# Paired value products over nearly all trips, with value loads, first-batch projection steps and the P1 evacuation rescheduled to match

A Trainium2 kernel in Tile, reviewed for correctness before it was run.

## The reference

~~~python
import numpy as np
import jax
import jax.numpy as jnp
def _softmax(x, axis=-1):
    return jax.nn.softmax(x, axis=axis)
def _gelu(x):
    return jax.nn.gelu(x, approximate=True)
def _silu(x):
    return jax.nn.silu(x)
def _sigmoid(x):
    return jax.nn.sigmoid(x)
def _layernorm(x, axis=-1, eps=1e-05):
    m = jnp.mean(x, axis=axis, keepdims=True)
    v = jnp.var(x, axis=axis, keepdims=True)
    return (x - m) / jnp.sqrt(v + eps)
def _scatter_add(tgt, idx, src, axis=0):
    return tgt.at[idx].add(src)
def _segment_sum(src, seg, n):
    return jax.ops.segment_sum(src, seg, n)
kernel_name = 'mk_xattn_seq_d1_seqx_r4_d89dcf'
def setup_inputs(seed: int=0):
    np.random.seed(seed)
    _w = jnp.asarray
    def _rec_inputs():
        import jax
        import jax.numpy as jnp
        _rk = jax.random.key(seed)
        x = -0.000125 + 0.9999 * jax.random.normal(jax.random.fold_in(_rk, 1), (8, 256, 1024), jnp.float32)
        _lenS = 256 - jax.random.randint(jax.random.fold_in(_rk, 7), (8,), 0, max(1, 256 // 4) + 1, jnp.int32)
        _lenS2 = 256 - jax.random.randint(jax.random.fold_in(_rk, 8), (8,), 0, max(1, 256 // 4) + 1, jnp.int32)
        _ctx_4096P = jax.random.normal(jax.random.fold_in(_rk, 11), (8, 16, 1024), jnp.float32)
        _ctx_4096c = jax.random.dirichlet(jax.random.fold_in(_rk, 511), 0.3 * jnp.ones((16,), jnp.float32), (8, 256))
        _ctx_4096t = jnp.einsum('bsk,bkd->bsd', _ctx_4096c, _ctx_4096P)
        _ctx_4096t = _ctx_4096t * jax.lax.rsqrt(jnp.mean(jnp.square(_ctx_4096t)) + 1e-12) * 0.953939
        ctx_4096 = 0.000227908 + 0.99994 * (_ctx_4096t + 0.3 * jax.random.normal(jax.random.fold_in(_rk, 611), (8, 256, 1024), jnp.float32))
        _validS = jnp.arange(256)[None, :] < _lenS[:, None]
        _validS2 = jnp.arange(256)[None, :] < _lenS2[:, None]
        _causal = jnp.tril(jnp.ones((256, 256), dtype=bool))
        mask_BxS2_bf1 = jnp.ones((8, 256), dtype=bool)
        return (x, ctx_4096, mask_BxS2_bf1)
    x, ctx_4096, mask_BxS2_bf1 = _rec_inputs()
    def _L0_xattn_setup():
        import jax, jax.numpy as jnp
        import numpy as np
        HIDDEN = 1024
        HEADS = 32
        HEAD_DIM = HIDDEN // HEADS
        LN_EPS = 1e-05
        def _split_heads(x):
            B, S, _ = x.shape
            return x.reshape(B, S, HEADS, HEAD_DIM).transpose(0, 2, 1, 3)
        key = jax.random.key(seed)
        ks = jax.random.split(key, 7)
        B, S, SLOTS = (2, 1024, 128)
        hidden_states = jax.random.normal(ks[0], (B, S, HIDDEN), dtype=jnp.float32)
        memory_keys = jax.random.normal(ks[1], (B, SLOTS, HIDDEN), dtype=jnp.float32)
        memory_values = jax.random.normal(ks[2], (B, SLOTS, HIDDEN), dtype=jnp.float32)
        attention_mask = jnp.ones((B, SLOTS), dtype=jnp.bool_)
        Wq = jax.random.normal(ks[3], (HIDDEN, HIDDEN), dtype=jnp.float32) / np.sqrt(HIDDEN)
        Wout = jax.random.normal(ks[4], (HIDDEN, HIDDEN), dtype=jnp.float32) / np.sqrt(HIDDEN)
        ln_gamma = jnp.ones((HIDDEN,), dtype=jnp.float32)
        ln_beta = jnp.zeros((HIDDEN,), dtype=jnp.float32)
        return dict(hidden_states=hidden_states, memory_keys=memory_keys, memory_values=memory_values, attention_mask=attention_mask, Wq=Wq, Wout=Wout, ln_gamma=ln_gamma, ln_beta=ln_beta)
    _L0_xattn_all = _L0_xattn_setup()
    _L0_xattn_in = {k: v for k, v in _L0_xattn_all.items() if k in ('Wq', 'Wout', 'ln_gamma', 'ln_beta')}
    del _L0_xattn_all
    return {'x': x, 'ctx_4096': ctx_4096, 'mask_BxS2_bf1': mask_BxS2_bf1, 'L0_xattn_Wq': _L0_xattn_in['Wq'], 'L0_xattn_Wout': _L0_xattn_in['Wout'], 'L0_xattn_ln_gamma': _L0_xattn_in['ln_gamma'], 'L0_xattn_ln_beta': _L0_xattn_in['ln_beta']}
def reference(x, ctx_4096, mask_BxS2_bf1, L0_xattn_Wq, L0_xattn_Wout, L0_xattn_ln_gamma, L0_xattn_ln_beta):
    import jax
    import jax.numpy as jnp
    def _L0_xattn_ref(hidden_states, memory_keys, memory_values, attention_mask, Wq, Wout, ln_gamma, ln_beta):
        import jax, jax.numpy as jnp
        import numpy as np
        HIDDEN = 1024
        HEADS = 32
        HEAD_DIM = HIDDEN // HEADS
        LN_EPS = 1e-05
        def _split_heads(x):
            B, S, _ = x.shape
            return x.reshape(B, S, HEADS, HEAD_DIM).transpose(0, 2, 1, 3)
        residual = hidden_states
        mu = jnp.mean(hidden_states, axis=-1, keepdims=True)
        var = jnp.var(hidden_states, axis=-1, keepdims=True)
        x = (hidden_states - mu) * jax.lax.rsqrt(var + LN_EPS) * ln_gamma + ln_beta
        Q = _split_heads(x @ Wq.T)
        K = _split_heads(memory_keys)
        V = _split_heads(memory_values)
        scale = HEAD_DIM ** (-0.5)
        scores = jnp.einsum('bhsd,bhtd->bhst', Q, K) * scale
        mask = attention_mask[:, None, None, :]
        scores = jnp.where(mask, scores, -jnp.inf)
        probs = jax.nn.softmax(scores, axis=-1)
        attn = jnp.einsum('bhst,bhtd->bhsd', probs, V)
        B, _, S, _ = attn.shape
        attn = attn.transpose(0, 2, 1, 3).reshape(B, S, HIDDEN)
        out = attn @ Wout.T
        return residual + out
    x = _L0_xattn_ref(x, ctx_4096, ctx_4096, mask_BxS2_bf1, L0_xattn_Wq, L0_xattn_Wout, L0_xattn_ln_gamma, L0_xattn_ln_beta)
    return x
_drawn_inputs = setup_inputs
def setup_inputs(seed=0):
    import zlib
    import numpy as np
    out = dict(_drawn_inputs(seed))
    spreads = {'L0_xattn_ln_gamma': (1.0, 0.2), 'L0_xattn_ln_beta': (0.0, 0.362)}
    factors = {}
    for name, (base, spread) in spreads.items():
        noise = np.random.default_rng([zlib.crc32(name.encode()), seed]).standard_normal(out[name].shape)
        drawn = base * np.exp(spread * noise) if base else spread * noise
        out[name] = jnp.asarray(drawn.astype(out[name].dtype))
    for name, factor in factors.items():
        out[name] = (out[name] * factor).astype(out[name].dtype)
    return out
~~~

## The kernel before

This version passed the check below.

Parts that the change does not touch are left out, as marked.

~~~python
import math
PLAN = {'wq': [[7, 'T1', 0, 'P'], [7, 'T1', 1, 'P'], [10, 'T2', 0, 'P'], [10, 'T2', 1, 'P'], [14, 'T1', 2, 'V'],
        [14, 'T1', 3, 'V'], [15, 'T2', 2, 'P'], [16, 'T2', 3, 'P'], [17, 'T3', 0, 'P'], [17, 'T3', 1, 'P'],
        [18, 'T4', 0, 'P'], [18, 'T4', 1, 'P'], [19, 'T3', 2, 'P'], [19, 'T3', 3, 'P'], [20, 'T4', 2, 'P'],
        [20, 'T4', 3, 'P']],
 'wo': [[4, 5, 1, 'P'], [4, 5, 0, 'P'], [5, 4, 1, 'P'], [12, 3, 1, 'V'], [9, 4, 3, 'P'], [7, 5, 2, 'P'],
        [10, 6, 2, 'P'], [8, 5, 3, 'P'], [11, 6, 1, 'P'], [13, 3, 0, 'P'], [14, 3, 3, 'P'], [12, 3, 2, 'P'],
        [5, 4, 0, 'P'], [11, 6, 0, 'P'], [9, 4, 2, 'P'], [12, 6, 3, 'P']],
 'keeps': [[8, 'B11', 0], [12, 'B11', 1], [13, 'B21', 0], [14, 'B21', 1], [11, 'T1', 0], [16, 'T1', 1],
           [19, 'T3', 0], [21, 'T3', 1]],
 'scaled': [[40, 1, 'A'], [49, 2, 'A'], [6, 0, 'A'], [40, 2, 'A'], [22, 0, 'A'], [55, 3, 'A'], [25, 3, 'A'],
            [3, 3, 'A'], [39, 0, 'A'], [22, 2, 'A'], [38, 3, 'A'], [62, 2, 'A'], [62, 0, 'A'], [54, 3, 'A'],
            [53, 0, 'A'], [60, 3, 'A'], [11, 2, 'A'], [55, 2, 'A'], [57, 0, 'A'], [12, 3, 'A'],
            [56, 3, 'A'], [39, 3, 'A'], [56, 2, 'A'], [13, 3, 'A'], [15, 0, 'A'], [21, 2, 'A'],
            [13, 2, 'A'], [4, 3, 'A'], [45, 2, 'A'], [49, 3, 'A'], [4, 2, 'A'], [6, 2, 'A'], [50, 0, 'A'],
            [6, 3, 'A'], [23, 3, 'A'], [31, 2, 'A'], [15, 2, 'A'], [41, 2, 'A'], [35, 2, 'A'], [2, 3, 'A'],
            [48, 2, 'A'], [36, 2, 'A'], [14, 2, 'A'], [17, 2, 'A'], [29, 3, 'A'], [7, 3, 'A'], [9, 2, 'A'],
            [17, 0, 'A'], [46, 3, 'A'], [57, 1, 'A'], [16, 3, 'A'], [45, 3, 'A']],
 'folds': 'PPPPPPPP',
 'b2': {'loads': [0, 1],
        'stats': [2, 3],
        'norms': [2, 3],
        'trans': [4, 4],
        'moves': [4, 4, 4, 4, 5, 5, 5, 5, 5, 5, 6, 6, 6, 6, 6, 6]},
 'b3': {'loads': [4, 5],
        'stats': [6, 7],
        'norms': [7, 7],
        'trans': [8, 8],
        'moves': [8, 8, 8, 8, 9, 9, 9, 9, 9, 9, 10, 10, 10, 10, 10, 10]},
 'norm2': 'PA',
 'norm3': 'AA',
 'SPLIT': 2,
 'rings': {'B11': [-10, -8], 'B21': [-9, -7], 'T1': [-6, -4], 'T3': [-1, 2]},
 'pslots': [list(range(-6, 8)), [-7, -6, -5, -4, -3, -2, -1, 0, 2, 3, 4, 5, 6, 7]],
 'xsums': [{'S1': -4, 'S2': -3, 'S4': -2, 'S3': 2}, {'S1': -5, 'S2': -4, 'S4': -3, 'S3': 1}],
 'foldat': [1, 1, 3, 3, 4, 5, 6, 7],
 'st0': [0, 0, 0, 0, 7, 1, 0, 0, 0, 0, 4, 1, 0, 3, 2, 0, 0, 0, 0, 2, 0, 0, 4, 3, 0, 1, 0],
 'stg': [0, 0, 0, 0, 5, 1, 0, 2, 3, 0, 1, 1, 0, 3, 0, 0, 0, 2, 0, 2, 2, 0, 2, 2, 0, 2, 0],
 'even': {'loads': [-22, -21],
          'stats': [-20, -19],
          'norms': [-18, -17],
          'trans': [-17, -16],
          'moves': [-13, -13, -13, -13, -13, -13, -13, -13, -12, -12, -12, -12, -12, -12, -12, -12]},
 'odd': {'loads': [-15, -14],
         'stats': [-13, -12],
         'norms': [-12, -11],
         'trans': [-10, -10],
         'moves': [-9, -9, -9, -9, -9, -9, -8, -8, -8, -8, -8, -8, -7, -7, -7, -7]},
 'aside': [0, 2, 3, 4, 5],
 'woload': [[0, 0, 3], [3, 0, -1], [3, 1, 1], [2, 0, 2], [2, 1, 2], [0, 1, 0]],
 'n11': 'V',
 'ste': [0, 0, 4, 0, 1, 1, 0, 2, 3, 0, 1, 1, 0, 3, 0, 0, 0, 2, 0, 2, 2, 0, 2, 2, 0, 2, 0],
 'p1late': [0, 3, 2, 4, 5],
 'qp': {'out00': 2,
        'out01': 2,
        'out10': 2,
        'out11': 2,
        'r1_01': 2,
        'x1None': 2,
        'v22': 1,
        'x7_1None': 1,
        'x1_0None': 2,
        'v2': 1,
        'wo11': 2,
        'v%0': 1,
        'x7_0None': 2,
        'k60': 2,
        'v58': 1,
        'v60': 2,
        'x2_0None': 1,
        'r1_11': 2,
        'v%2': 1,
        'v%4': 1,
        'v%6': 1,
        'x1_1None': 2,
        'k56': 2,
        'v0': 2,
        'mv2_2': 2,
        'mv13': 2},
 'vearly': {'62': 'b', '60': 'z'},
 'rs': [0, 1, 1, 1],
 'rs0': [-1, -1, 2, 2],
 'bufs': {'ptp': 4, 'vp': 1, 'asp': 2},
 'vsplit': 8,
 'pairs': [11, 13, 15, 17, 19, 21, 23, 25, 27, 29, 31, 33, 35, 37, 39, 41, 43, 45, 47, 49, 51, 53, 55],
 'vlate': {'18': 'a',
           '22': 'a',
           '24': 'a',
           '38': 'a',
           '8': 'a',
           '20': 'a',
           '14': 'a',
           '40': 'a',
           '32': 'z',
           '10': 'a',
           '12': 'a',
           '16': 'a',
           '26': 'a',
           '28': 'b',
           '30': 'a',
           '34': 'a',
           '36': 'b',
           '42': 'a',
           '44': 'b',
           '46': 'a',
           '48': 'a',
           '50': 'a',
           '52': 'b',
           '54': 'a'},
 'vtail': 56,
 'vo': [4, 5, 6, 7],
 'again': [58, 59],
 'head': 1,
 'tail63': 1}
from contextlib import ExitStack
from functools import partial
import concourse.bass as bass
import concourse.tile as tile
from concourse import mybir
from concourse.bass import ds, ts
from concourse.masks import make_identity
from concourse._compat import with_exitstack
F32 = mybir.dt.float32
U8 = mybir.dt.uint8
AF = mybir.ActivationFunctionType
ALU = mybir.AluOpType
P = 128
HEADS = 32
LN_EPS = 1e-5
MASKED = 3.0e38
NO_SCORE = 1.0e38
@with_exitstack
def xattn_kernel(
    ctx: ExitStack,
    tc: tile.TileContext,
    x: bass.AP,
    kv: bass.AP,
    mask: bass.AP,
    wq_: bass.AP,
    woT: bass.AP,
    gamma: bass.AP,
    beta: bass.AP,
    out: bass.AP,
):
    nc = tc.nc
    B, S, D = x.shape
    T = mask.shape[2]
    HD = D // HEADS
    NC = D // P
    NQ = NC
    NH = P // HD
    NS = S // P
    NT = T // P
    NO = D // 512
    K = 32
    NA = P // K
    NI = T // (2 * K)
    assert NH == 4 and NS == 2 and NT == 2 and S == 256 and T == 256 and NA == 4
    NEG_SCALE = -1.0 / math.sqrt(HD)
    N = B * NQ
    const = ctx.enter_context(tc.tile_pool(name="const", bufs=1))
    xp = ctx.enter_context(tc.tile_pool(name="xp", bufs=2))
    rp = ctx.enter_context(tc.tile_pool(name="rp", bufs=PLAN.get('bufs',{}).get('rp',4)))
    lnp = ctx.enter_context(tc.tile_pool(name="lnp", bufs=2))
    kp = ctx.enter_context(tc.tile_pool(name="kp", bufs=2))
    vp = ctx.enter_context(tc.tile_pool(name="vp", bufs=PLAN.get('bufs',{}).get('vp',2)))
    atp = ctx.enter_context(tc.tile_pool(name="atp", bufs=3))
    ep = ctx.enter_context(tc.tile_pool(name="ep", bufs=PLAN.get('bufs',{}).get('ep',4)))
    ptp = ctx.enter_context(tc.tile_pool(name="ptp", bufs=PLAN.get('bufs',{}).get('ptp',3)))
    asp = ctx.enter_context(tc.tile_pool(name="asp", bufs=PLAN.get('bufs',{}).get('asp',3)))
    up = ctx.enter_context(tc.tile_pool(name="up", bufs=1))
    sm = ctx.enter_context(tc.tile_pool(name="sm", bufs=8))
    dram = ctx.enter_context(tc.tile_pool(name="dram", bufs=1, space=bass.MemoryType.DRAM))
    PS = bass.MemoryType.PSUM
    ps_s = ctx.enter_context(tc.tile_pool(name="ps_s", bufs=4, space=PS))
    ps_v = ctx.enter_context(tc.tile_pool(name="ps_v", bufs=2, space=PS))
    ps_q = ctx.enter_context(tc.tile_pool(name="ps_q", bufs=1, space=PS))
    ps_o = ctx.enter_context(tc.tile_pool(name="ps_o", bufs=1, space=PS))
    NK = D // P // 2
    ring = const.tile([P, NK, NK, P], F32, tag="ring", name="ring")
    ident = ring[:, 0, 0, :]
    make_identity(nc, ident)
    mhalf = const.tile([P, NS], F32, tag="mhalf", name="mhalf")
    nc.gpsimd.memset(mhalf, -0.5)
    ctx.enter_context(tc.manual_schedule())
    busy = ps_s.tile([P, P], F32, tag="sc", name="busy")
    for _ in range(32):
        nc.tensor.transpose(busy, ident, ident)
    xs, ks, vs, rs = {}, {}, {}, {}
    QP = PLAN.get('qp', {})
    at_end = []
    in_loop = []
    def issue(key, to, of):
        mode = QP.get(key, 0)
        if mode == 2 and key[0] == 'r' and key[:2] != 'ri':
            mode = 1
        if mode == 0 or not in_loop:
            nc.sync.dma_start(to, of)
        elif mode == 1:
            nc.gpsimd.dma_start(to, of)
        else:
            at_end.append(partial(nc.gpsimd.dma_start, to, of))
    def per(n):
        return f"{n}" if n < 24 or n >= 56 else f"%{n % 8}"
    def pb(b, first=4):
        return f"{b}_" if b < first or b == B - 1 else ""
    def load_x(b, s, h=None):
        if b not in xs:
            xs[b] = xp.tile([P, NS, D], F32, tag="x", name=f"x_{b}")
        cols = ds(0, D) if h is None else ts(h, 512)
        issue(f'x{pb(b)}{s}{h}', xs[b][:, s, cols], x[b, ts(s, P), cols])
    def load_k(n):
        b, g = divmod(n, NQ)
        ks[n] = kp.tile([P, 2, T], F32, tag="k", name=f"k_{n}")
        issue(
            f'k{per(n)}', ks[n], kv[b, g // 2, :, : 2 * T].rearrange("p (g t) -> p g t", g=2)
        )
    VSPLIT = PLAN.get('vsplit', 0)
    loaded, read = set(), set()
    VTAIL = PLAN.get('vtail', 0)
    VO = PLAN.get('vo', (0, 1, 2, 3))
    if VSPLIT:
        v_all = vp.tile([P, 2, NI, P], F32, tag="v", name="v_all")
    def load_v(n):
        b, g = divmod(n, NQ)
        assert n not in loaded, ('twice', n)
        if VSPLIT and not (VTAIL and n >= VTAIL):
# ... lines 228 to 236 left out
        else:
            vs[n] = vp.tile([P, 2, NI, P], F32, tag="v", name=f"v_{n}")
# ... lines 239 to 243 left out
    def load_res(b, s, h):
        rs[b, s, h] = rp.tile([P, 512], F32, tag="r", name=f"r_{b}_{s}_{h}")
        issue(f'r{pb(b, 2)}{s}{h}', rs[b, s, h], x[b, ts(s, P), ts(h, 512)])
    gam = const.tile([P, NC], F32, tag="gam", name="gam")
    bet = const.tile([P, NC], F32, tag="bet", name="bet")
    gs = const.tile([P, NC], F32, tag="gs", name="gs")
    turn = gs[:, :NK]
    qa = const.tile([P, NQ, S + 1], F32, tag="qa", name="qa")
    wq = const.tile([P, NC, NC, P], F32, tag="wq", name="wq")
    qlo = const.tile([P, NK, S], F32, tag="qlo", name="qlo")
    qhi = ring[:, 0:2].rearrange("p o (e c) q -> p (o e) (c q)", e=2)
    kept = {
        name: dram.tile([P, NK, NK * P], F32, tag=name, name=f"kept_{name}")
        for name in ("T1", "T3", "B11", "B21")
    }
    wo = const.tile([P, 7, NK, 512], F32, tag="wo", name="wo")
# ... lines 260 to 276 left out
    def load_mask(b):
        mk = sm.tile([P, 2, T], U8, tag="mk", name=f"mk_{b}", bufs=1)
# ... lines 279 to 299 left out
    WO_LOADS = PLAN.get('woload', [[B12, 0, -1], [B22, 0, -1], [B11, 0, -1], [B12, 1, -1], [B22, 1, -1], [B11, 1, -1]])
# ... lines 301 to 305 left out
    def ln_stats(b, s, parts=range(3), later=None):
        if s == 0 and 0 in parts:
            mvs[b] = sm.tile([P, NS, 2], F32, tag="mv", name=f"mv_{b}", bufs=2)
            rstds[b] = sm.tile([P, NS], F32, tag="rstd", name=f"rstd_{b}", bufs=2)
        if 0 in parts:
            sts[b, s] = sm.tile([P, 2, 6], F32, tag="st", name=f"st_{b}_{s}", bufs=2)
# ... lines 312 to 317 left out
        ve = sm.tile([P, 1], F32, tag="ve", name=f"ve_{b}_{s}", bufs=2)
# ... lines 319 to 325 left out
    def ln_norm(b, s, engine):
        if engine is nc.scalar:
            shift = sm.tile([P, 1], F32, tag="shift", name=f"shift_{b}_{s}", bufs=2)
# ... lines 329 to 340 left out
    xnT0 = lnp.tile([P, NC, S + 1], F32, tag="xnT", name="xnT_0")
    xnTs[0] = lambda c: xnT0[:, c, :]
    px0 = {}
    def transpose_x0(s):
        for g in range(2):
            px0[s, g] = ps_v.tile([P, NC // 2, P], F32, tag="pv", name=f"px0_{s}_{g}")
# ... lines 347 to 357 left out
    def first_q(s, chunks=range(NC)):
        if s == 0:
            pqs[0] = ps_q.tile([P, 512], F32, tag="pq", name="pq_0")
# ... lines 361 to 368 left out
    def transpose_x1(p):
        if p == 0:
            tile_ = lnp.tile([P, NC * (S + 1)], F32, tag="xnT", name="xnT_1")
            px1["to"] = tile_[:, : NC * S].rearrange("p (c t) -> p c t", c=NC)
            xnTs[1] = lambda c: px1["to"][:, c, :]
        pt = px1[p] = ps_v.tile([P, 2, S], F32, tag="pv", name=f"px1_{p}")
# ... lines 375 to 379 left out
    def blocks_x(b, s):
        if s == 0:
            xes[b] = xp.tile([P, NA, NC, NS, K], F32, tag="x", name=f"xe_{b}")
# ... lines 383 to 386 left out
    def move_x(b, part):
        if 0 in part:
            tile_ = lnp.tile([P, NC * (S + 1)], F32, tag="xnT", name=f"xnT_{b}")
# ... lines 390 to 398 left out
    def make_q(n, second=False, chunks=range(NC)):
        b, o = divmod(n, NQ)
        if chunks[0] == 0:
            if second:
                bank = ps_o.tile([P, 512], F32, tag="po", name=f"pq_{n}")
            else:
                bank = ps_q.tile([P, 512], F32, tag="pq", name=f"pq_{n}")
# ... lines 406 to 422 left out
    SPLIT = 2
    PRODUCTS_Q = (
# ... lines 425 to 427 left out
    FACTORS = {
# ... lines 429 to 431 left out
    W_AT = {"B11": (0, 0), "B21": (0, NK), "B12": (NK, 0), "B22": (NK, NK),
            "T2": (NK, 0), "T3": (0, 0), "T4": (0, NK)}
    X_AT = {"A11": (0, 0), "A12": (0, 1), "A21": (1, 0), "A22": (1, 1),
# ... lines 435 to 440 left out
    LOADED = {("B11", 0): 2, ("B21", 0): 0, ("B11", 1): 1, ("B21", 1): 2, ("T1", 0): 0, ("T1", 1): 1,
# ... lines 442 to 473 left out
    def query_product(b, p):
        name, half = PRODUCTS_Q[p]
        begins = name not in ("P2", "P4")
        if begins:
            pqs[b] = ps_q.tile([P, 2, S], F32, tag="pq", name=f"pq_{b}_{name}")
# ... lines 479 to 512 left out
    def mask_bias(b):
        mbs[b] = sm.tile([P, T], F32, tag="mb", name=f"mb_{b}", bufs=1)
        nc.vector.tensor_scalar(mbs[b], mks.pop(b), 1.0, -MASKED, ALU.subtract, ALU.mult)
    def scores(n, part=range(NS)):
        if 0 in part:
            scs[n] = [
                ps_s.tile([P, NS, T], F32, tag="sc", name=f"sc_{n}_{j}") for j in range(NH)
            ]
        for s in part:
            for j in range(NH):
# ... lines 523 to 526 left out
                )
    def softmax(*args):
        for _ in softmax_parts(*args):
            pass
    tails = []
    nexts = []
    SCALED_BY = {}
    ENGINES = {"P": nc.gpsimd, "A": nc.scalar, "V": nc.vector}
    for q, j, e in PLAN.get("scaled", [[q, 3, "A"] for q in range(6, 16)]):
        SCALED_BY[q, j] = ENGINES[e]
    def softmax_parts(n, copies=(), ahead=(), between=(), hooks={}, fill=()):
# ... lines 538 to 542 left out
        pT = pTs[n] = ptp.tile([P, 2, NI, NH, NS, K], F32, tag="pT", name=f"pT_{n}")
        pc = asp.tile([P, NI, NH, NS, K], F32, tag="pc", name=f"pc_{n}")
        es, mns, dens = {}, {}, {}
        def exps(j, part=range(NS)):
            if 0 in part:
                es[j] = ep.tile([P, NS, T], F32, tag="e", name=f"e_{n}_{j}")
                mns[j] = sm.tile([P, NS], F32, tag="mn", name=f"mn_{n}_{j}")
                dens[j] = sm.tile([P, NS], F32, tag="den", name=f"den_{n}_{j}")
# ... lines 551 to 560 left out
        def normalize(j):
# ... lines 562 to 564 left out
            rden = sm.tile([P, NS], F32, tag="rden", name=f"rden_{n}_{j}")
# ... lines 566 to 593 left out
        else:
            exps(0)
            while tails:
                tails.pop()()
            late = "p1" in hooks
            if not late:
                for done in list(pvs):
                    copy_at(done)
            exps(1)
            for hook in hooks.get("soon", ()):
                hook()
            exps(2)
            normalize(0)
            for hook in hooks.get("p1", ()):
                hook()
            exps(3)
# ... lines 610 to 612 left out
        if n <= NQ:
            for copy in copies:
                copy()
        for hook in hooks.get(0, ()):
            hook()
        normalize(1)
        fill_in()
        blocks(0)
        for hook in hooks.get(1, ()):
            hook()
        normalize(2)
# ... lines 624 to 670 left out
    def values_pair(n):
        both = [
            ps_v.tile([P, 2, 2, NS, K], F32, tag="pv", name=f"pv_{n}_{r}") for r in range(2)
# ... lines 674 to 676 left out
    def values(n, to=None):
        pvs[n] = to or [
            ps_v.tile([P, 2, NS, K], F32, tag="pv", name=f"pv_{n}_{r}") for r in range(2)
# ... lines 680 to 692 left out
    def copy_at(n):
        b, c = divmod(n, NQ)
        k, c = divmod(c, NK)
        if c == 0:
            ats[b, k] = atp.tile([P, NK, NS, NA, K], F32, tag="at", name=f"at_{b}_{k}")
# ... lines 698 to 701 left out
    PRODUCTS = (
# ... lines 703 to 706 left out
    STEPS = ((0, 0, 0), (4, 0, 3), (0, 1, 2), (0, 2, 2), (0, 2, 1), (0, 1, 2), (0, 0, 3), (0, 1, 2),
             (0, 2, 0))
    ENDS = ((0, 0, 2), (0, 0, 5), (0, 0, 5)) + ((0, 0, 4),) * 4 + ((0, 0, 0),)
    ENDS_TO = {2: (0, 0), 3: (0, 1), 4: (1, 1), 5: (1, 0), 6: (1, 1), 7: (0, 1)}
    def steps_of(b):
        if b == B - 2:
            return ENDS
        if b == 0:
            if 'st0' in PLAN:
                return tuple(tuple(PLAN['st0'][3 * i : 3 * i + 3]) for i in range(9))
            return STEPS[:1] + ((0, 6, 0), (0, 2, 0), (0, 4, 1), (0, 3, 1)) + STEPS[5:]
        if b in (2, 4):
# ... lines 719 to 729 left out
    def sum_at(b, name, c=slice(0, NK)):
        if name == "S2" and c.start == 0:
            s2s[b] = up.tile([P, NK, P], F32, tag="s2", name=f"s2_{b}")
# ... lines 733 to 740 left out
    def product_steps(b, steps):
        for step in steps:
# ... lines 743 to 746 left out
            if b == B - 2 and name in ("A12", "S2"):
                begins = name == "A12"
                if begins and c == 0:
                    po_q[0] = ps_q.tile([P, 512], F32, tag="pq", name=f"po_{b}_{name}")
                po = po_q[0] if begins else po
            elif b in P1_ASIDE and name == "A11":
                if c == 0:
                    p1_pos[b] = ps_q.tile([P, 512], F32, tag="pq", name=f"po_{b}_{name}")
                po = p1_pos[b]
            elif begins and c == 0:
                po = pos[b] = ps_o.tile([P, 512], F32, tag="po", name=f"po_{b}_{name}")
# ... lines 758 to 762 left out
    def keep_p1(b):
        p1s[b] = up.tile([P, 512], F32, tag="p1", name=f"p1_{b}")
        nc.scalar.copy(p1s[b], p1_pos.get(b) or pos[b])
    po_q, ends_kept = [None], {}
    def copy_po(b, i):
        if "tile" not in ends_kept:
            tile_ = lnp.tile([P, NC * (S + 1)], F32, tag="xnT", name="ends")
# ... lines 770 to 811 left out
    START = 3
# ... lines 813 to 821 left out
    PAIRED = range(SPLIT, B, 2)
# ... lines 823 to 857 left out
    WO_SUMS = PLAN.get("wo", [(3, T3, 0), (4, T3, 1), (5, T2, 0), (6, T2, 1), (7, T3, 2), (8, T3, 3), (8, T2, 2),
        (9, T2, 3), (10, T4, 0), (11, T4, 1),(11,T4, 2), (12, T4, 3), (12, T1, 0), (13, T1, 1),(13,T1, 2),
        (14, T1, 3)])
    WQ_SUMS = PLAN["wq"]
# ... lines 862 to 869 left out
    KEEPS = PLAN["keeps"]
    kept_at = {(name, half): n for n, name, half in KEEPS}
    RINGS = PLAN["rings"]
# ... lines 873 to 886 left out
        for which, pair, slot in WO_LOADS:
            assert pair != o // 2 or where_o[T2 if which == B11 else T3, o] > slot
        assert where_o[T3, o] >= 0 and where_o[T4, o] >= 3 + o // 2
    for table, first in ((steps_of(0), True), (steps_of(3), False)):
        t = [3 * i + p for i, row in enumerate(table) for p, k in enumerate(row) for _ in range(k)]
        assert len(t) == 28
        if not first or 0 in P1_ASIDE:
            assert t[3] <= 4 and t[4] >= 3 and t[7] >= 5 and t[7] <= 7 and t[0] >= 2
        for lo, hi, k in ((8, 10, 8), (11, 13, 12), (14, 19, 16), (20, 22, 20), (23, 25, 24)):
            assert lo <= t[k] and t[k + 3] <= hi, (t, k)
        if first:
            for k in range(28):
                which, c = PRODUCTS[k // 4][1], k % 4
                if (which, c) in where_o:
                    assert where_o[which, c] < NQ + t[k] // 3, (which, c)
    S3_SLOTS = [(b, NQ * b + {0: NQ, 1: NQ - 1}.get(b, NQ - 2)) for b in range(B)]
    FOLDS_AT = {}
    begun, ended = {q: -1 for q in range(START)}, {q: -1 for q in range(START)}
    for n in range(N):
        for q in new_qs[n]:
            begun[q] = ended[q] = n
        if n in halves:
            (begun if n % 2 else ended)[halves[n]] = n
    for o, n in enumerate(PLAN.get('foldat', range(NQ))):
        FOLDS_AT.setdefault(n, []).append(o)
        assert ended[o] <= n < begun[NQ + o] and n >= (-1 if o < START else 0), (o, n, ended[o], begun[NQ + o])
    away, rings = {n: [] for n in range(N)}, {n: [] for n in range(N)}
    for n, name, half in KEEPS:
        away[n].append(partial(keep_wq, name, half))
    for b in PAIRED[1:]:
        for name, slots in RINGS.items():
            for half, slot in enumerate(slots):
                rings[NQ * b + slot].append(partial(load_ring, b, name, half))
    ln_stats(0, 0)
    first_parts = (0, 1, 2) if PLAN.get('head') else (1, 2)
    if not PLAN.get('head'):
        ln_stats(0, 1, (0,))
    ln_norm(0, 0, nc.vector)
    ln_stats(0, 1, first_parts)
    transpose_x0(0)
    early, late = ((0, 1, 2, 6, 3, 7), (5, 4)) if PLAN.get('head') else ((0, 1, 2, 3, 6, 7), (4, 5))
    on_vector = (5, 6, 7) if PLAN.get('head') else (6, 7)
    for c in early + late:
        copy_x0(0, c, nc.vector if c in on_vector else nc.scalar)
    nc.gpsimd.tensor_copy(xnT0[:, :, S], bet)
    nc.gpsimd.tensor_scalar(gs, gam, NEG_SCALE, 1.0, ALU.mult, ALU.mult)
    ln_norm(0, 1, nc.vector)
    first_q(0, early + late)
    mask_bias(0)
    transpose_x0(1)
    scores(0, (0,))
    for c in range(NC):
        copy_x0(1, c, nc.scalar if c < NC // 2 else nc.vector)
    first = softmax_parts(0, (partial(copy_q, 1), partial(copy_q, 2)), (), (), {}, [
        partial(ln_stats, 1, 0), partial(ln_stats, 1, 1),
        partial(ln_norm, 1, 0, nc.vector),
    ])
    next(first)
    first_q(1)
    make_q(1, second=True, chunks=range(2))
    if 0 in FOLDS_AT.get(-1, ()):
        fold(0, ENGINES[PLAN.get('folds', 'PPPPPPPP')[0]])
    next(first)
    scores(0, (1,))
    make_q(1, second=True, chunks=range(2, NC))
    make_q(2)
    for _ in first:
        pass
    for o in FOLDS_AT.get(-1, ()):
        if o:
            fold(o, ENGINES[PLAN.get('folds', 'PPPPPPPP')[o]])
    ln_norm(1, 1, ENGINES[PLAN.get('n11','P')])
    V_EARLY = {int(k): v for k, v in PLAN.get('vearly', {}).items()}
    assert all((k % 2 == 0 or k < VSPLIT) and k >= 2 for k in V_EARLY)
    PAIRS = PLAN.get('pairs', [])
    assert all(p % 2 for p in PAIRS)
    P1_LATE = tuple(PLAN.get('p1late', ()))
    steps, evacuations = {}, {n: [] for n in range(N + 1)}
    for b in range(B - 1):
        done, ends = 0, b == B - 2
        for i, counts in enumerate(steps_of(b)):
            n = NQ * (b + 1) + i
            for place, k in enumerate(counts):
                steps.setdefault((n, place), []).append((b, range(done, done + k)))
                done += k
        for i, *what in (
            ((2, keep_p1), (3, take_po_q), *((i, copy_po, i) for i in range(3, 8))) if ends else
            ((1, keep_p1), *(((2, add_p1, 0, 0),) if b in P1_ASIDE and b not in P1_LATE else ()), (2, take if b in P1_LATE else store, 0, 0), (3, take, 0, 1), (4, take, 1, 1), (6, store, 1, 0),
             (7, store, 1, 1), (8, store, 0, 1))
        ):
            evacuations[NQ * (b + 1) + i].append((what[0], b, *what[1:]))
    def project_steps(n, place):
        for one in steps.get((n, place), ()):
            product_steps(*one)
    AGAIN = PLAN.get('again', (N - 4, N - 4))
    in_loop.append(True)
    for n in range(N):
        b, i = divmod(n - NQ, NQ)
        new_q = new_qs[n]
        between = []
        if n % 2 == 0 and n + 4 < N:
            between.append(partial(load_k, n + 4))
        V_LATE = PLAN.get('vlate', {})
        ahead = [partial(load_v, n)] if n > 1 and (n % 2 == 0 or n < VSPLIT) and n not in V_EARLY and str(n) not in V_LATE else []
        if V_LATE.get(str(n - 1)) == 'a':
            ahead.append(partial(load_v, n - 1))
        if V_LATE.get(str(n - 1)) == 'b':
            between.append(partial(load_v, n - 1))
        if n + 1 in V_EARLY and V_EARLY[n + 1] == "a":
            ahead.append(partial(load_v, n + 1))
        if n + 1 in V_EARLY and V_EARLY[n + 1] == "b":
            between.append(partial(load_v, n + 1))
        between += rings[n]
        if b >= 0:
            if b == B - 2 and i - 1 in (5, 6):
                between.append(partial(send, b, *ENDS_TO[i - 1]))
            if i == 3 and b in P1_LATE:
                between.append(partial(send, b, 0, 0))
        for row, slot in enumerate(PLAN.get('rs0' if n < 2 * NQ - 3 else 'rs', (0, 1, 2, 3))):
            one, late = divmod(n - NQ - slot, NQ)
            if late == 0 and 0 <= one < B - 1 and (one == 0) == (n < 2 * NQ - 3):
                between.append(partial(load_res, one, *((0, 0), (0, 1), (1, 1), (1, 0))[row]))
        between += [partial(load_x, *args) for args in loads[n]]
        between += [partial(load_mask, one) for one in masks[n]]
        for which, pair, slot in WO_LOADS:
            if n == slot:
                between.append(partial(load_wo, which, pair))
        if n in (3, 4):
            between.append(partial(load_wo, B21, n - 3))
        for s in range(NS):
            if n == AGAIN[s]:
                if s == 0:
                    again = xp.tile([P, NS, D], F32, tag="x", name="x_again")
                between.append(partial(issue, f'again{s}', again[:, s, :], x[B - 1, ts(s, P), :]))
        if V_LATE.get(str(n - 1)) == 'z':
            between.append(partial(load_v, n - 1))
        if n + 1 in V_EARLY and V_EARLY[n + 1] == "z":
            between.append(partial(load_v, n + 1))
        if n + 1 < N:
            scores(n + 1)
        project_steps(n, 0)
        hooks, now, behind = {}, [], []
        for what, one, *args in evacuations[n]:
            if one == B - 2:
                now.append(partial(what, one, *args))
            else:
                place = 0 if i in (3, 4, 6) or i < 3 and what is not add_p1 else "soon" if i == 2 else 1
                if one in (2, 4) and what is keep_p1:
                    place = "soon"
                if one not in P1_ASIDE and i in (1, 2):
                    place = "p1" if what is keep_p1 else "soon"
                hooks.setdefault(place, []).append(partial(what, one, *args))
        if n in PAIRS:
            values_pair(n - 3)
        elif n >= 2 and n + 1 not in PAIRS:
            values(n - 2)
        project_steps(n, 1)
        copies = [partial(copy_q, q) for q in new_q]
        if n in halves and n % 2 == 0:
            make_q(halves[n], second=True, chunks=range(NC // 2, NC))
            copies.insert(0, partial(copy_q, halves[n]))
        for q in new_q:
            make_q(q)
        if n in products:
            query_product(*products[n])
            copies.append(partial(copy_product, *products[n]))
        for one in now:
            one()
        fill = []
        if n < 2:
            transpose_x1(2 * n)
            transpose_x1(2 * n + 1)
            fill = [partial(copy_x1, 2 * n), partial(copy_x1, 2 * n + 1)]
        elif n <= NQ:
            fill = [partial(ln_stats, *args, parts=(i,)) for args in stats[n] for i in range(3)]
            fill += [partial(blocks_x, *args) for args in trans[n]]
        if n + 1 < N:
            softmax(n + 1, copies, ahead, between, hooks, fill)
        else:
            copy_at(n - 2)
            while tails:
                tails.pop()()
            for load in ahead + between:
                load()
        if b >= 0 and i == 1:
            sum_at(b, "S2", *((slice(NK - 1, NK),) if b == B - 2 else ()))
        later = []
        if n > NQ:
            for args in stats[n]:
                ln_stats(*args, later=later)
        for args in norms[n]:
            ln_norm(*args, ENGINES[PLAN.get("norm%d" % args[0], "AA")[args[1]]])
        if n > NQ:
            for args in trans[n]:
                blocks_x(*args)
        for args in moves[n]:
            move_x(*args)
        for one in away[n]:
            one()
        for one in biases[n]:
            mask_bias(one)
        if n == NQ:
            nc.gpsimd.tensor_tensor(turn, qa[:, NK:, S], qa[:, :NK, S], ALU.subtract)
        project_steps(n, 2)
        for one, slot in S3_SLOTS:
            if n == slot:
                sum_at(one, "S3")
        if b >= 0:
            for name in {2: ("S4",), 3 if b == B - 2 else 5: ("S1",)}.get(i, ()):
                sum_at(b, name)
            if i == 0 and b == B - 2:
                sum_at(b, "S2", slice(0, NK - 1))
        while after:
            after.pop(0)()
        for one, name in x_sums[n]:
            for part in range(2):
                sum_x(one, name, part)
        if b == B - 2:
            if i > 2:
                add_kept(b, i, *ENDS_TO[i])
        elif b >= 0 and i == 2 and b in P1_LATE:
            add_p1(b, 0, 0)
        elif b >= 0 and i in (3, 4, 5):
            add_p1(b, *{3: (0, 1), 4: (1, 1), 5: (1, 0)}[i])
        for one in later:
            one()
        if n in halves and n % 2:
            make_q(halves[n], second=True, chunks=range(NC // 2))
        for o in FOLDS_AT.get(n, ()):
            fold(o, ENGINES[PLAN.get("folds", "PPPPPPPP")[o]])
        for one in sums[n]:
            one()
        while at_end:
            at_end.pop(0)()
        if N - NQ + 2 < n < N - 1:
            c = n - (N - NQ + 3)
            if c == 0:
                last = ps_q.tile([P, 512], F32, tag="pq", name="po_last")
            end_steps(last, "A11", B11, (c,), (0,))
    assert not at_end and not nexts
    in_loop.clear()
    send(B - 2, *ENDS_TO[7])
    add_kept(B - 2, 2, *ENDS_TO[2])
    send(B - 2, *ENDS_TO[2])
    r00, r01, r10, r11 = (again[:, s, ts(h, 512)] for s in range(NS) for h in range(2))
    def end_store(s, h, cols=slice(0, 512)):
        nc.sync.dma_start(
            out[B - 1, ts(s, P), ds(512 * h + cols.start, cols.stop - cols.start)],
            again[:, s, ds(512 * h + cols.start, cols.stop - cols.start)],
        )
    nc.scalar.copy(end_p1, last)
    end_sum(slice(0, 2), nc.gpsimd)
    nc.gpsimd.tensor_tensor(r00, r00, end_p1, ALU.add)
    nc.gpsimd.tensor_tensor(r01, r01, end_p1, ALU.add)
    to_c11, to_c21, to_c22, to_c12 = (
        ps_s.tile([P, 512], F32, tag="sc", name=f"po_end_{i}") for i in range(4)
    )
    for c in range(2):
        end_steps(to_c11, "A12", B21, (c,), (0,))
        end_steps(to_c21, "A22", T4, (c,), (0,))
    values(N - 2)
    copy_at(N - 2)
    end_sum(slice(2, 3), nc.gpsimd)
    end_steps(last, "S3", T3, range(NK))
    end_add(r10, last)
    end_add(r11, last)
    s2t2 = ps_o.tile([P, 512], F32, tag="po", name="po_end_s2")
    end_steps(s2t2, "S2", T2, range(2), (0,))
    values(N - 1)
    copy_at(N - 1)
    end_sum(slice(3, 4), nc.vector)
    first_cols, last_cols = slice(0, 384), slice(384, 512)
    end_steps(to_c22, "S1", T1, range(2), (0,))
    end_steps(s2t2, "S2", T2, (2,))
    for r in (r01, r10, r11):
        end_add(r, s2t2)
    end_steps(to_c22, "S1", T1, (2,))
    end_steps(to_c11, "A12", B21, (2,))
    end_steps(to_c21, "A22", T4, (2,))
    end_steps(to_c22, "S2", T2, (3,))
    end_steps(to_c22, "S1", T1, (3,))
    end_add(r11, to_c22)
    end_store(1, 1)
    end_add(r01, to_c22)
    end_steps(to_c21, "A22", T4, (3,))
    end_steps(to_c21, "S2", T2, (3,))
    end_add(r10, to_c21)
    end_store(1, 0)
    end_steps(to_c11, "A12", B21, (3,))
    end_add(r00, to_c11)
    end_store(0, 0)
    for cols in (first_cols, last_cols):
        po = to_c12[:, cols] if cols.start == 0 else ps_v.tile([P, P], F32, tag="pv", name="po_end")
        end_steps(po, "S4", B22, range(NK), (0,), cols)
        end_add(r01[:, cols], po)
        end_store(0, 1, cols)
def kernel(x, ctx_4096, mask_BxS2_bf1, L0_xattn_Wq, L0_xattn_Wout, L0_xattn_ln_gamma, L0_xattn_ln_beta):
    import numpy as np
    import concourse.bacc as bacc
    from concourse.bass_utils import run_bass_kernel_spmd
    x = np.ascontiguousarray(x)
    v = np.ascontiguousarray(ctx_4096)
    B, T, D = v.shape
    order = np.arange(T).reshape(T // 64, 2, 32).transpose(1, 0, 2).reshape(T)
    keys = v.transpose(0, 2, 1)[:, :, order].reshape(B, D // 256, 2, P, T)
    keys = keys.transpose(0, 1, 3, 2, 4).reshape(B, D // 256, P, 2 * T)
    values = v.reshape(B, T // 64, 64, D // 256, 2, P).transpose(0, 3, 2, 4, 1, 5)
    values = np.tile(values.reshape(B, D // 256, 64, 4 * T), (1, 1, 2, 1))
# ... lines 1195 to 1209 left out
    args = [
        nc.dram_tensor(n, a.shape, mybir.dt.from_np(a.dtype), kind="ExternalInput").ap()
        for n, a in arrays.items()
    ]
    args.append(nc.dram_tensor("out_0_dram", x.shape, F32, kind="ExternalOutput").ap())
    with tile.TileContext(nc) as tc:
        xattn_kernel(tc, *args)
    r = run_bass_kernel_spmd(nc, [arrays], core_ids=[0])
    return r.results[0]["out_0_dram"]
~~~

## The change

The change runs the attention-times-values products two heads-groups at a time over nearly the whole loop, by extending `pairs` from trip 3 to trip 61. The early value loads move one trip later through `vlate`, so that the single `v_all` buffer is refilled only after a pair has read it. One projection step of batch 0 moves from place 1 to place 2 of trip 9, because its operand now arrives later. For batches 2 and 4, `keep_p1` is issued just before the next query product, so the shared `pq` bank is freed sooner.

~~~diff
--- before.py
+++ after.py
@@ -33,9 +33,9 @@
  'rings': {'B11': [-10, -8], 'B21': [-9, -7], 'T1': [-6, -4], 'T3': [-1, 2]},
  'pslots': [list(range(-6, 8)), [-7, -6, -5, -4, -3, -2, -1, 0, 2, 3, 4, 5, 6, 7]],
  'xsums': [{'S1': -4, 'S2': -3, 'S4': -2, 'S3': 2}, {'S1': -5, 'S2': -4, 'S4': -3, 'S3': 1}],
  'foldat': [1, 1, 3, 3, 4, 5, 6, 7],
- 'st0': [0, 0, 0, 0, 7, 1, 0, 0, 0, 0, 4, 1, 0, 3, 2, 0, 0, 0, 0, 2, 0, 0, 4, 3, 0, 1, 0],
+ 'st0': [0, 0, 0, 0, 6, 2, 0, 0, 0, 0, 4, 1, 0, 3, 2, 0, 0, 0, 0, 2, 0, 0, 4, 3, 0, 1, 0],
  'stg': [0, 0, 0, 0, 5, 1, 0, 2, 3, 0, 1, 1, 0, 3, 0, 0, 0, 2, 0, 2, 2, 0, 2, 2, 0, 2, 0],
  'even': {'loads': [-22, -21],
           'stats': [-20, -19],
           'norms': [-18, -17],
@@ -81,10 +81,11 @@
  'rs': [0, 1, 1, 1],
  'rs0': [-1, -1, 2, 2],
  'bufs': {'ptp': 4, 'vp': 1, 'asp': 2},
  'vsplit': 8,
- 'pairs': [11, 13, 15, 17, 19, 21, 23, 25, 27, 29, 31, 33, 35, 37, 39, 41, 43, 45, 47, 49, 51, 53, 55],
- 'vlate': {'18': 'a',
+ 'pairs': [3, 5, 7, 9, 11, 13, 15, 17, 19, 21, 23, 25, 27, 29, 31, 33, 35, 37, 39, 41, 43, 45, 47, 49, 51, 53, 55, 57, 59, 61],
+ 'vlate': {'2': 'a', '3': 'a', '4': 'a', '5': 'a', '6': 'a', '7': 'a',
+           '18': 'a',
            '22': 'a',
            '24': 'a',
            '38': 'a',
            '8': 'a',
@@ -1024,16 +1025,17 @@
             between.append(partial(load_v, n + 1))
         if n + 1 < N:
             scores(n + 1)
         project_steps(n, 0)
-        hooks, now, behind = {}, [], []
+        hooks, now, ready = {}, [], []
         for what, one, *args in evacuations[n]:
             if one == B - 2:
                 now.append(partial(what, one, *args))
             else:
                 place = 0 if i in (3, 4, 6) or i < 3 and what is not add_p1 else "soon" if i == 2 else 1
                 if one in (2, 4) and what is keep_p1:
-                    place = "soon"
+                    ready.append(partial(what, one, *args))
+                    continue
                 if one not in P1_ASIDE and i in (1, 2):
                     place = "p1" if what is keep_p1 else "soon"
                 hooks.setdefault(place, []).append(partial(what, one, *args))
         if n in PAIRS:
@@ -1046,8 +1048,10 @@
             make_q(halves[n], second=True, chunks=range(NC // 2, NC))
             copies.insert(0, partial(copy_q, halves[n]))
         for q in new_q:
             make_q(q)
+        for one in ready:
+            one()
         if n in products:
             query_product(*products[n])
             copies.append(partial(copy_product, *products[n]))
         for one in now:
~~~

## The check

The check is the build for the chip, then a run in the instruction-level simulator with its race detector on. The run must end, and the outputs must be finite and agree with the reference within bounds. The ways it can end:

A. it passes
B. a data race: two accesses to the same memory (SBUF, PSUM or DRAM) that nothing orders, a PSUM bank conflict among them
C. a semaphore race: a wait that different increments can meet, or an increment or clear that is not ordered with a wait and can change what the wait sees
D. deadlock or hang: instructions wait on each other for ever, whether the build finds the cycle, the simulator stops, or the run times out
E. NaN or inf turns up in an output or on the way
F. wrong values: finite, but they differ from the reference by more than the check allows
G. a read of memory that was never written or still holds another tile's data, or an access out of bounds
H. the build refuses the kernel: no space, an operand or instruction that the hardware rules do not allow, or a check of the builder such as low-precision accumulation
I. the chip stops the program with an error

## The review, before the run

The main risk is that `values(n-2)` becomes `values_pair(n-3)`. On newly paired trips, the even member of each pair is produced one trip later. Every consumer of an `at` chunk has to tolerate that.

**v_all, trips 2 to 9.** Safe.
- `values_pair(0)` runs in trip 3. `load_v(2)` follows it inside `softmax(4)`, and `load_v(3)` comes in trip 4.
- The pair of 2 and 3 is read in trip 5. The same pattern holds to `load_v(7)` in trip 8 and the pair of 6 and 7 in trip 9.
- `load_v(8)` follows in trip 9. Nothing is loaded twice, because `str(n) not in V_LATE` removes the old load.

**v tail with `vp` at one slot.** Unchanged. The last readers of `v_all` and of what `load_v(56)` and `load_v(58)` load are still in trips 57, 59 and 61, at the same place in the TensorE order. The DMA waits therefore close no new cycle.

**pT, four slots.** Trip n-1 holds n-3 to n. The pair in trip n reads two of them before `softmax(n+1)` writes a fifth. Safe.

**PSUM `pv`.** A pair tile is 256 fp32 values per partition, which fits one bank, and there are two slots. `copy_at` drains them in the same trip. Safe.

**`st0`.** It still totals 28. `t[3]` = 4, `t[4]` = 4 and `t[7]` = 5 meet the asserts. In trip 9, place 1 now stops at A12 chunk 1, and chunks 2 and 3 wait for place 2, after `softmax(10)` has copied 6 and 7. Right.

**`keep_p1` for batches 2 and 4.** The A11 product is finished in trip 24 or 40, place 2. The ScalarE copy now precedes the next `pq` tile in the code, and Tile orders the bank reuse. The old `p1` tile was last added at i = 5 of the previous batch. Safe.

**Last batch.** `end_steps(last, "A11", B11, (c,), (0,))` runs in trip 59 + c and needs head group 56 + c. Pairs arrive in trips 59 and 61, and 60 and 61 come singly in trips 62 and 63. Safe.

**Batch 6 (B - 2) sums.** This is the place that deserves the least trust. Most batches form S2 at i = 1, which is the odd trip of that batch's last pair. Batch 6 splits the work. At i = 0, trip 56, the code runs `sum_at(b, "S2", slice(0, NK - 1))`. Trip 57 adds only chunk 3.

S2 contains A22, whose chunk c lies in `at[6, 1]` and comes from head group 52 + c. The closing code shows the same dependence: `end_sum(slice(2, 3), ...)` comes only after `copy_at(N - 2)`. Chunk 2 of batch 6 therefore needs group 54.

- Before: 57 was not in `PAIRS`, so trip 56 ran `values(54)`. `softmax(57)` copied it, and the sum followed.
- After: 57 is in `PAIRS`, so `elif n >= 2 and n + 1 not in PAIRS` skips trip 56. Group 54 is computed by `values_pair(54)` in trip 57.

In trip 56, `at_6_1` has been opened by `copy_at(52)` and holds chunks 0 and 1 only. The sum over `slice(0, 3)` reads chunk 2 with no earlier writer in that tile. Tile can only order the later write after this read; it cannot invent the missing producer.

`atp` has three slots and `at_6_1` is the fourteenth tile of its tag. Those bytes are left from an older `at` tile, probably `at_5_0`. The simulator refuses such a read. Without that refusal, S2, S4 and S1 of batch 6 would be finite and wrong.

No race is expected, since slot reuse and the later write are both ordered. `st0` was adjusted for this same delay in batch 0, but the batch 6 sum was not.

Numerics, shapes and layouts are otherwise unchanged.

Chances: A 6%, B 2%, C 1%, D 4%, E 1%, F 7%, G 76%, H 3%, I 0%.

Forecast: G

## The result

The version read memory that it had not written, or went out of bounds.

~~~text
RuntimeError: Attempt to read data for sbuf tensor at_6_1_7442 (id: 1201) accessed memory that's potentially conflicting with
  - at_5_0_5973 (line 698, id: 968)
~~~

## The repair

A later version passed the same check. Against the failing version:

~~~diff
--- before.py
+++ after.py
@@ -1067,19 +1067,19 @@
         if n + 1 < N:
             softmax(n + 1, copies, ahead, between, hooks, fill)
         else:
             copy_at(n - 2)
             while tails:
                 tails.pop()()
             for load in ahead + between:
                 load()
         if b >= 0 and i == 1:
-            sum_at(b, "S2", *((slice(NK - 1, NK),) if b == B - 2 else ()))
+            sum_at(b, "S2", *((slice(NK - 2, NK),) if b == B - 2 else ()))
         later = []
         if n > NQ:
             for args in stats[n]:
                 ln_stats(*args, later=later)
         for args in norms[n]:
             ln_norm(*args, ENGINES[PLAN.get("norm%d" % args[0], "AA")[args[1]]])
         if n > NQ:
             for args in trans[n]:
                 blocks_x(*args)
@@ -1093,19 +1093,19 @@
             nc.gpsimd.tensor_tensor(turn, qa[:, NK:, S], qa[:, :NK, S], ALU.subtract)
         project_steps(n, 2)
         for one, slot in S3_SLOTS:
             if n == slot:
                 sum_at(one, "S3")
         if b >= 0:
             for name in {2: ("S4",), 3 if b == B - 2 else 5: ("S1",)}.get(i, ()):
                 sum_at(b, name)
             if i == 0 and b == B - 2:
-                sum_at(b, "S2", slice(0, NK - 1))
+                sum_at(b, "S2", slice(0, NK - 2))
         while after:
             after.pop(0)()
         for one, name in x_sums[n]:
             for part in range(2):
                 sum_x(one, name, part)
         if b == B - 2:
             if i > 2:
                 add_kept(b, i, *ENDS_TO[i])
         elif b >= 0 and i == 2 and b in P1_LATE:
~~~

## Which parts matter

Each of these was run through the same check:

- only the part of the repair at lines 1076 to 1076 (from `sum_at(b, "S2", *((slice(NK - 1, NK),) if b == B - 2 else ()))`) of the failing version: read memory that it had not written, or went out of bounds, as before
- only the part of the repair at lines 1102 to 1102 (from `sum_at(b, "S2", slice(0, NK - 1))`) of the failing version: read memory that it had not written, or went out of bounds ("RuntimeError: Attempt to read data for sbuf tensor s2_6_7569 (id: 1233) accessed memory that's potentially conflicting with /   - s2_5_6767 (line 733, id: 1100)")

## Why

**What the sum needs.** For batch 6 (`B - 2`) the failing version forms S2 in two parts. At i = 0 it runs `sum_at(b, "S2", slice(0, NK - 1))`, and at i = 1 it passes `slice(NK - 1, NK)`. With D = 1024, `NK` is 4, so trip 56 sums chunks 0, 1 and 2, and trip 57 sums chunk 3.

`copy_at` splits a group number by `NQ` and then by `NK`. Groups 52 to 55 are therefore chunks 0 to 3 of `at_6_1`, and chunk 2 is group 54.

**Before the change.** 57 was not in `pairs`. In trip 56 the branch `elif n >= 2 and n + 1 not in PAIRS:` ran `values(54)`. `softmax(57)` copied the result, and the sum came later in the same trip.

**After the change.**
- Trip 55 runs `values_pair(52)`, and `softmax(56)` in that trip copies the results into chunks 0 and 1.
- In trip 56, n + 1 = 57 is in `PAIRS`, so no value product is issued.
- The S2 sum of trip 56 reads chunk 2 of `at_6_1`.
- Trip 57 runs `values_pair(54)`, and only then are chunks 2 and 3 written.

The read comes first in the code, so Tile can only make the later write wait for it.

**The message.** `atp` has three slots. `at_6_1` is the fourteenth tile of tag `at` and `at_5_0` is the eleventh, three earlier, so they share a slot if slots are taken in turn. The bytes of chunk 2 still belong to `at_5_0`; the tool names that tile, though not the chunk. The line it names, 698, is the `atp.tile` call in `copy_at` once the one line added to `PLAN` is counted.

**The repair.** Trip 56 now sums `slice(0, NK - 2)`, chunks 0 and 1, which exist. Trip 57 sums `slice(NK - 2, NK)`, chunks 2 and 3, after `softmax` has copied the pair. The second call starts at 2, so the `c.start == 0` branch does not allocate S2 anew. This cures the fault: each chunk is summed after its producer, and all four are summed once.

**The part runs.** Both lines are needed.
- With only line 1076 changed, trip 56 still reads chunk 2, and the failure is as before.
- With only line 1102 changed, the `at_6_1` read is gone, which identifies the trip 56 sum as the reader. Chunk 2 of S2 is then never formed. A later read of `s2_6` meets bytes of `s2_5` in the one-slot `up` pool.

The repair leaves `st0`, `vlate`, the other new pairs and the `ready` list untouched. The repaired version passes with them, so they are not the cause. Taking 57 out of `pairs` should also remove the fault, since trips 56 and 57 would again run `values(54)` and `values(55)`. That was not run.

**Not settled.** The body of `sum_at` and the product tables are left out. The evidence does not show which instruction first read the missing `s2_6` chunk, or exactly which operands S2 combines.

## On a chip

Yes, by the code: the later write of chunk 2 is ordered after the read, so the sum would always take data of `at_5_0`, and what is built on S2 for batch 6 would be finite and wrong with no error raised. No run on a chip is shown, and the refusal of the read belongs to the simulator.

## The review in hindsight

The review was right, in letter and in cause. The deciding step was to follow consumers of the `at` chunks, the S2 sum of batch 6 among them, and compare the trip of the producer before and after. It applied `elif n >= 2 and n + 1 not in PAIRS` to trip 56 and found that group 54 had moved to trip 57, while `slice(0, NK - 1)` still asked for chunk 2 in trip 56. It also guessed the older tile, "probably `at_5_0`", from the three slots of `atp`, and the message bears this out.

Two statements go further than the printed code. "S2 contains A22" and "S2, S4 and S1 of batch 6 would be finite and wrong" assume how the sums are formed, and the body of `sum_at` is left out. The forecast needs the first only in that the sum reads `at_6_1`, which the message and the part runs bear out; it does not depend on the second.

The places it closed as safe (`v_all`, the v tail, the `pT` slots, PSUM `pv`, `st0`, `keep_p1` and the last batch) are all kept unchanged in the version that passed.

## What to carry to other kernels

When a producer is moved to a later trip, list every consumer of its output and recompute the trip of both, above all for batches that follow their own schedule. Here, of the batches whose S2 the loop sums, batch 6 alone began that sum at i = 0, one trip before the others. Automatic dependency tracking cannot order a read after a write that the code issues later; it makes the write wait for the read. When a range is split over two trips, move both bounds together: shortening the first part alone left a chunk that was never written.
